# Graph network with edge attention, message passing and normalized node layers

A Trainium2 kernel in raw Bass, and a series of changes to it. Each change is traced through the code, then its result is given.

The kernel runs graph layers over 3125 nodes, padded to 3200, and 50000 edges, padded to 98 groups of 512 that are sorted so that a masked scan along the edges sums each node's segment. Each phase is a `Stage` with its own buffers and semaphores; on exit the semaphores are cleared and freed and all engines meet at a barrier. In an edge phase sync loads indices and edge data, gpsimd gathers table rows by indirect DMA, the tensor engine transposes and multiplies, the vector engine scans, and the scalar engine copies PSUM out for sync to store. Most edge buffers come in two slots chosen by `u`, and semaphore counts that grow with the group number `g` order every reuse of a slot. The first groups are peeled as Python steps so that `first` can leave out waits that have no earlier group.

## The inputs

The reference program's inputs, by name, type and shape:

~~~text
x: float32 [3125, 128]
src: int32 [50000]
dst: int32 [50000]
edge_attr_128: float32 [50000, 128]
edge_attr_4: float32 [50000, 4]
edge_attr_8: float32 [50000, 8]
edge_type_32: int32 [50000]
node_type_16: int32 [3125]
L0_gnn_Wk: float32 [2, 16, 128, 128]
L0_gnn_Wq: float32 [2, 16, 128, 128]
L0_gnn_Wv: float32 [2, 16, 128, 128]
L0_gnn_Wa: float32 [2, 16, 128, 128]
L0_gnn_Watt: float32 [2, 8, 32, 16, 16]
L0_gnn_Wmsg: float32 [2, 8, 32, 16, 16]
L0_gnn_pri: float32 [2, 8, 32]
L0_gnn_skip: float32 [2, 16]
L0_gnn_ln_g: float32 [2, 128]
L0_gnn_ln_b: float32 [2, 128]
L0_gnn_ff_w: float32 [128, 128]
L0_gnn_ff_b: float32 [128]
L1_gnn_We: float32 [128, 128]
L1_gnn_be: float32 [128]
L1_gnn_W1: float32 [256, 128]
L1_gnn_b1: float32 [128]
L1_gnn_W2: float32 [128, 128]
L1_gnn_b2: float32 [128]
L2_gnn_W_up_s: float32 [32, 32]
L2_gnn_W_up_v: float32 [32, 32]
L2_gnn_A1: float32 [8, 64]
L2_gnn_b1: float32 [64]
L2_gnn_A2: float32 [64, 64]
L2_gnn_b2: float32 [64]
L2_gnn_A3: float32 [64, 128]
L2_gnn_W_out_s: float32 [64, 32]
L2_gnn_W_out_v: float32 [64, 32]
L3_gnn_W1: float32 [128, 128]
L3_gnn_b1: float32 [128]
L3_gnn_g1: float32 [128]
L3_gnn_bt1: float32 [128]
L3_gnn_W2: float32 [128, 128]
L3_gnn_b2: float32 [128]
L3_gnn_g2: float32 [128]
L3_gnn_bt2: float32 [128]
~~~

## The kernel

This version passes the check below. Parts that the changes do not touch are left out, as marked.

~~~python
from contextlib import ExitStack
import concourse.bass as bass
import concourse.mybir as mybir
F32, I32, BF16, U8 = mybir.dt.float32, mybir.dt.int32, mybir.dt.bfloat16, mybir.dt.uint8
ALU = mybir.AluOpType
ACT = mybir.ActivationFunctionType
AX = mybir.AxisListType
P = 128
N, E = 3125, 50000
NT = -(-N // P)
NP = NT * P
W = 512
J = W // P
G = 98
EP = G * W
CH = 400
NC = NP // CH
TILES = EP // P
NTYPES, RELS, HEADS, HS, LAYERS = 16, 32, 8, 16, 2
BIG = 1.0e30
FAR = 1.0e6
class Stage:
    def __init__(self, nc, tag):
        self.nc, self.tag = nc, tag
        self.stack = ExitStack()
        self.sems = []
    def sb(self, name, shape, dt=F32):
        return self.stack.enter_context(self.nc.sbuf_tensor(f"{self.tag}_{name}", shape, dt))
    def ps(self, name, shape=(P, W)):
        return self.stack.enter_context(self.nc.psum_tensor(f"{self.tag}_{name}", list(shape), F32))
    def sem(self, name):
        s = self.nc.alloc_semaphore(f"{self.tag}_{name}")
        self.sems.append(s)
        return s
    def block(self):
        return self.stack.enter_context(self.nc.Block())
    def __enter__(self):
        return self
    def __exit__(self, *exc):
        self.stack.close()
        if exc[0] is None:
            self.nc.clear_and_free_semaphores(self.sems)
            self.nc.all_engine_barrier()
        return False
def pairs(eng, step):
    for g in range(4):
        step(g // 2, g % 2)
    with eng.Fori(2, G // 2) as it:
        step(it, 0)
        step(it, 1)
def first(it, u=0, back=1):
    return isinstance(it, int) and 2 * it + u < back
def linked(eng, sem):
    done = [0]
    def link(ins):
        done[0] += 1
        ins.then_inc(sem, 1)
        eng.wait_ge(sem, done[0])
    return link
def constants(nc, K):
    with Stage(nc, "cst") as s:
        made = s.sem("made")
        hid = s.sb("hid", [P, P], I32)
        pid = s.sb("pid", [P, 1], I32)
        hidf = s.sb("hidf", [P, P])
        pidf = s.sb("pidf", [P, 1])
        block = s.block()
        @block.gpsimd
        def _(pool):
            link = linked(pool, made)
            link(nc.gpsimd.memset(K.ident[:, :], 0.0))
# ... lines 72 to 82 left out
            def link(ins):
                done[0] += 1
                ins.then_inc(made, 1)
                dve.wait_ge(made, done[0])
# ... lines 87 to 93 left out
def graph_index(nc, K, D):
    C = EP // P
    with Stage(nc, "idx") as s:
# ... lines 97 to 119 left out
        def _(sp):
# ... lines 121 to 124 left out
            with nc.allow_non_contiguous_dma(reason="one number of each tile"):
                sp.dma_start(D.coarse.rearrange("(t o) -> t o", o=1),
                             D.dst.rearrange("(t c) -> t c", c=P)[:, P - 1:P]).then_inc(coarse_in, 16)
            sp.wait_ge(coarse_in, 16)
            sp.dma_start(coarse_i[:, :], D.coarse.partition_broadcast(P)).then_inc(coarse_in, 16)
            sp.wait_ge(made, 6)
            sp.dma_start(D.same.rearrange("(p c) -> p c", p=P), same8[:, :]).then_inc(back, 16)
            sp.dma_start(D.start_bias.rearrange("(p c) -> p c", p=P), bias[:, :]).then_inc(back, 16)
            sp.dma_start(D.kvrow.rearrange("(p c) -> p c", p=P), row[:, :]).then_inc(back, 16)
            sp.wait_ge(back, 48)
            sp.dma_start(K.same[:, :], D.same.partition_broadcast(P)).then_inc(back, 16)
            sp.wait_ge(made, 24)
            with nc.allow_non_contiguous_dma(reason="one number of each node"):
                sp.dma_start(D.degree.rearrange("(t p) -> p t", p=P), K.degree[:, :]).then_inc(back, 16)
            sp.wait_ge(back, 80)
        @block.gpsimd
        def _(pool):
            nc.gpsimd.iota(node_i[:, :], pattern=[[P, NT]], base=0, channel_multiplier=1).then_inc(fetched, 1)
            pool.wait_ge(made, 12)
            for k in range(2):
                for t in range(NT):
                    nc.gpsimd.indirect_dma_start(
                        fine[:, k, t, :], None, D.dst.rearrange("(t c) -> t c", c=P),
                        bass.IndirectOffsetOnAxis(ap=tile_i[:, k, t:t + 1], axis=0)).then_inc(fine_in, 16)
        @block.vector
        def _(dve):
            link = linked(dve, made)
            dve.wait_ge(loaded, 64)
            link(nc.vector.tensor_tensor(same[:, :], dst[:, :], prev[:, :], ALU.is_equal))
            link(nc.vector.tensor_copy(same8[:, :], same[:, :]))
            link(nc.vector.tensor_scalar(bias[:, :], same[:, :], -1.0, BIG, ALU.add, ALU.mult))
            link(nc.vector.tensor_scalar(row[:, :], src[:, :], RELS, None, ALU.mult))
            link(nc.vector.tensor_tensor(row[:, :], row[:, :], ety[:, :], ALU.add))
            dve.wait_ge(fetched, 1)
            link(nc.vector.tensor_copy(node[:, :], node_i[:, :]))
            dve.wait_ge(coarse_in, 32)
            for k, op in enumerate((ALU.is_le, ALU.is_lt)):
                link(nc.vector.tensor_tensor(cmp[:, :, :],
                                             coarse_i[:, :].unsqueeze(1).broadcast_to([P, NT, TILES]),
                                             node[:, :].unsqueeze(2).broadcast_to([P, NT, TILES]), op))
                link(nc.vector.tensor_reduce(tile_f[:, k, :], cmp[:, :, :], AX.X, ALU.add))
            link(nc.vector.tensor_scalar(tile_f[:, :, :], tile_f[:, :, :], TILES - 1.0, None, ALU.min))
            link(nc.vector.tensor_copy(tile_i[:, :, :], tile_f[:, :, :]))
            dve.wait_ge(fine_in, 2 * NT * 16)
            for k, op in enumerate((ALU.is_le, ALU.is_lt)):
                link(nc.vector.tensor_tensor(cmp[:, :, 0:P], fine[:, k, :, :],
                                             node[:, :].unsqueeze(2).broadcast_to([P, NT, P]), op))
                link(nc.vector.tensor_reduce(within[:, k, :], cmp[:, :, 0:P], AX.X, ALU.add))
            link(nc.vector.scalar_tensor_tensor(count[:, :, :], tile_f[:, :, :], float(P), within[:, :, :], ALU.mult, ALU.add))
            link(nc.vector.tensor_tensor(K.degree[:, :], count[:, 0, :], count[:, 1, :], ALU.subtract))
            link(nc.vector.tensor_scalar(K.has[:, :], K.degree[:, :], 0.0, None, ALU.is_gt))
            link(nc.vector.tensor_scalar(tmp[:, :], count[:, 0, :], -1.0, 0.0, ALU.add, ALU.max))
            link(nc.vector.tensor_copy(K.end[:, :], tmp[:, :]))
            link(nc.vector.scalar_tensor_tensor(start[:, :], K.has[:, :], -FAR, count[:, 1, :], ALU.mult, ALU.add))
            link(nc.vector.tensor_scalar(start[:, :], start[:, :], FAR, None, ALU.add))
            link(nc.vector.tensor_copy(K.start[:, :], start[:, :]))
def clear_edge_rows(nc, D):
    per = EP // P // 8
    with Stage(nc, "clr") as s:
        zeroed, stored = s.sem("zeroed"), s.sem("stored")
        zero = s.sb("zero", [P, per * P])
        block = s.block()
        @block.vector
        def _(dve):
            nc.vector.memset(zero[:, :], 0.0).then_inc(zeroed, 1)
# ... lines 190 to 196 left out
def to_rows(nc, K, tag, x, rows=None, dram=None, width=P, col=0, start=None, limit=None):
    with Stage(nc, tag) as s:
# ... lines 199 to 228 left out
        if start is not None:
            @block.gpsimd
            def _(pool):
                for t in range(NT):
                    if t % J == 0:
                        pool.wait_ge(copied, t // J + 1)
                    nc.gpsimd.indirect_dma_start(dram, bass.IndirectOffsetOnAxis(ap=start[:, t:t + 1], axis=0),
                                                 rows[:, t, :], None, bounds_check=limit,
                                                 oob_is_err=False).then_inc(stored, 16)
                pool.wait_ge(stored, 16 * NT)
def ends(nc, K, D, tag, out, per_head=False):
    src, width = (D.att_sums, P + HEADS) if per_head else (D.sums, P)
    with Stage(nc, tag) as s:
# ... lines 242 to 248 left out
        @block.gpsimd
        def _(pool):
            for t in range(NT):
                nc.gpsimd.indirect_dma_start(rows[:, t, :], None, src,
                                             bass.IndirectOffsetOnAxis(ap=K.end[:, t:t + 1], axis=0)).then_inc(fetched, 16)
        @block.vector
        def _(dve):
# ... lines 256 to 279 left out
        def _(act):
            for k in range(n):
                m = min(NT, k * J + J) - k * J
                act.wait_ge(turned, k + 1)
                nc.scalar.activation(out[:, k * W:k * W + m * P], bank[k % 2][:, 0:m * P], ACT.Copy).then_inc(copied, 1)
def linear(nc, K, tag, out, terms, bias=None, func=ACT.Identity, row_term=None, prepare=None):
    with Stage(nc, tag) as s:
        loaded, summed, done = s.sem("loaded"), s.sem("summed"), s.sem("done")
# ... lines 288 to 295 left out
        def _(sp):
            for i, (wd, _) in enumerate(terms):
                sp.dma_start(w[i][:, :], wd[:, :]).then_inc(loaded, 16)
            if bias is not None:
                sp.dma_start(b[:, :], bias.rearrange("(p o) -> p o", o=1)).then_inc(loaded, 16)
            if row_term is not None:
                sp.dma_start(rw[:, :], row_term[0].rearrange("(o p) -> o p", o=1)).then_inc(loaded, 16)
# ... lines 303 to 316 left out
        def _(act):
            if bias is not None:
                act.wait_ge(loaded, loads)
            for c in range(NC):
                act.wait_ge(summed, c + 1)
                nc.scalar.activation(out[:, c * CH:(c + 1) * CH], acc[c % 2][:, 0:CH], func,
                                     bias=b[:, 0:1] if bias is not None else 0.0).then_inc(done, 1)
def layernorm(nc, K, tag, x, out, gain=None, shift=None, add=None, mix=None):
    with Stage(nc, tag) as s:
# ... lines 326 to 338 left out
        def part(c):
            return slice(c * CH, (c + 1) * CH)
        @block.sync
        def _(sp):
            if affine:
                sp.dma_start(gb[:, 0:1], gain.rearrange("(p o) -> p o", o=1)).then_inc(loaded, 16)
                sp.dma_start(gb[:, 1:2], shift.rearrange("(p o) -> p o", o=1)).then_inc(loaded, 16)
# ... lines 346 to 359 left out
        def _(act):
            if affine:
                act.wait_ge(loaded, 32)
            for c in range(NC + 1):
# ... lines 364 to 368 left out
                if c >= 1:
                    d = c - 1
                    act.wait_ge(varied, c)
                    if d >= 2:
                        act.wait_ge(inverted, d - 1)
                    nc.scalar.activation(sd[:, d % 2, :], var[d % 2][:, 0:CH], ACT.Sqrt, bias=K.eps[:, 0:1]).then_inc(rooted, 1)
        @block.vector
        def _(dve):
# ... lines 377 to 408 left out
def typed_linear(nc, K, tag, x, weights, outs):
    M = len(weights)
    with Stage(nc, tag) as s:
# ... lines 412 to 417 left out
        def _(sp):
            for m in range(M):
                sp.dma_start(w[:, m, :, :], weights[m].rearrange("t d o -> d t o")).then_inc(loaded, 16)
        @block.vector
        def _(dve):
            def chunk(c):
                for t in range(NTYPES):
                    if not (isinstance(c, int) and t < 2):
                        dve.wait_ge(used, c * NTYPES + t - 1)
                    nc.vector.scalar_tensor_tensor(xm[:, t % 2, :], K.ntype[:, bass.ds(c * CH, CH)], float(t),
                                                   x[:, bass.ds(c * CH, CH)], ALU.is_equal, ALU.mult).then_inc(masked, 1)
            chunk(0)
            with dve.Fori(1, NC) as c:
# ... lines 431 to 446 left out
        def _(act):
            with act.Fori(0, NC) as c:
                act.wait_ge(used, (c + 1) * NTYPES)
                for m in range(M):
                    nc.scalar.activation(outs[m][:, bass.ds(c * CH, CH)], acc[m][:, 0:CH], ACT.Copy).then_inc(copied, 1)
def sum_edges(nc, K, D, tag, table=None, linear_in=None):
    with Stage(nc, tag) as s:
# ... lines 454 to 465 left out
        def store(sp, it, u, g):
            sp.wait_ge(copied, g + 1)
            sp.dma_start(sums[bass.ds(g, 1), :, :, :].rearrange("g p j d -> (g p) j d"), out[u][:, :, :]).then_inc(stored[u], 16)
        @block.sync
        def _(sp):
            def step(it, u):
                g = it * 2 + u
                if table is not None:
                    if not first(it, u, 2):
                        sp.wait_ge(msg_in[u], it * 64)
                    sp.dma_start(idx[u][:, :], D.src4[bass.ds(g, 1), :, :].rearrange("g p j -> (g p) j")).then_inc(idx_in[u], 16)
                else:
                    if not first(it, u, 2):
                        sp.wait_ge(scanned, g - 1)
                    sp.dma_start(rows[u][:, :], linear_in[:, bass.ds(g * W, W)]).then_inc(msg_in[u], 16)
                if not first(it, u, 2):
                    store(sp, it, u, g - 2)
# ... lines 483 to 487 left out
        if table is not None:
            @block.gpsimd
            def _(pool):
                def step(it, u):
                    g = it * 2 + u
                    pool.wait_ge(idx_in[u], it * 16 + 16)
                    if not first(it, u, 2):
                        pool.wait_ge(turned, g - 1)
                    pool.sem_inc(began, 1)
                    for j in range(J):
                        nc.gpsimd.indirect_dma_start(rows[u][:, j * P:(j + 1) * P], None, table,
                                                     bass.IndirectOffsetOnAxis(ap=idx[u][:, j:j + 1], axis=0)).then_inc(msg_in[u], 16)
                pairs(pool, step)
        @block.tensor
        def _(pe):
            def step(it, u):
                g = it * 2 + u
                if table is not None:
                    pe.wait_ge(msg_in[u], it * 64 + 64)
                    if not first(it, u, 2):
                        pe.wait_ge(scanned, g - 1)
                    for j in range(J):
                        last = nc.tensor.transpose(msg[u][:, j * P:(j + 1) * P], rows[u][:, j * P:(j + 1) * P], K.ident[:, :])
                    last.then_inc(turned, 1)
                if not first(it, u, 1):
                    turn_back(g - 1, 1 - u, first(it, u, 3))
# ... lines 514 to 524 left out
            def step(it, u):
                g = it * 2 + u
                if table is not None:
                    dve.wait_ge(turned, g + 1)
                    data = msg[u]
                else:
                    dve.wait_ge(msg_in[u], it * 16 + 16)
                    data = rows[u]
                if not first(it, u, 2):
                    dve.wait_ge(turned_back, g - 1)
                if not first(it, u, 1):
                    dve.wait_ge(scanned, g)
                nc.vector.tensor_tensor_scan(run[u][:, :], K.same[:, bass.ds(g * W, W)], data[:, :],
                                             0.0 if first(it, u, 1) else run[1 - u][:, W - 1:W],
                                             ALU.mult, ALU.add).then_inc(scanned, 1)
# ... lines 540 to 542 left out
            def step(it, u):
                g = it * 2 + u
                act.wait_ge(turned_back, g + 1)
                if not first(it, u, 2):
                    act.wait_ge(stored[u], it * 16)
                nc.scalar.activation(out[u][:, :, :].rearrange("p j d -> p (j d)"), back[u][:, :], ACT.Copy).then_inc(copied, 1)
            pairs(act, step)
def relation_table(nc, K, D, tag, layer, key, value):
    Q = 4
    with Stage(nc, tag) as s:
# ... lines 553 to 564 left out
        @block.gpsimd
        def _(pool):
            nc.gpsimd.memset(wk[:, :, :], 0.0).then_inc(zeroed, 1)
            nc.gpsimd.memset(wv[:, :, :], 0.0).then_inc(zeroed, 1)
        @block.sync
        def _(sp):
            for h in range(HEADS):
                sp.dma_start(pri[h * HS:(h + 1) * HS, :], D.L0_gnn_pri[layer, h, :].partition_broadcast(HS)).then_inc(loaded, 16)
            sp.wait_ge(zeroed, 2)
            for h in range(HEADS):
# ... lines 575 to 604 left out
        def _(act):
            def tile(t):
                if not isinstance(t, int):
                    act.wait_ge(product, t * 16)
                nc.scalar.activation(kv[:, 0, :], key[:, bass.ds(t * P, P)], ACT.Copy).then_inc(node_in, 1)
                nc.scalar.activation(kv[:, 1, :], value[:, bass.ds(t * P, P)], ACT.Copy).then_inc(node_in, 1)
                for c in range(8):
                    act.wait_ge(product, t * 16 + 2 * c + 2)
# ... lines 613 to 633 left out
def attention(nc, K, D, tag):
    V = P + HEADS
    with Stage(nc, tag) as s:
# ... lines 637 to 653 left out
        weight = [s.sb(f"weight{u}", [P, W]) for u in range(2)]
        value = [s.sb(f"value{u}", [P, W]) for u in range(2)]
        message = s.sb("message", [P, W])
        run = [s.sb(f"run{u}", [P, W]) for u in range(2)]
        den = [s.sb(f"den{u}", [P, W]) for u in range(2)]
        out = [s.sb(f"out{u}", [P, J, V]) for u in range(2)]
        pq, pk, pv, pshift, pdiff, pback, pden = (s.ps(x) for x in ("pq", "pk", "pv", "pshift", "pdiff", "pback", "pden"))
        rows_d = D.query_rows.rearrange("(g j p) d -> g p j d", j=J, p=P)
        sums = D.att_sums.rearrange("(g j p) d -> g p j d", j=J, p=P)
        kvrow = D.kvrow.rearrange("(g j p) -> g p j", j=J, p=P)
        block = s.block()
        @block.sync
        def _(sp):
            def store(u, g):
                sp.wait_ge(copied, 2 * (g + 1))
                sp.dma_start(sums[bass.ds(g, 1), :, :, :].rearrange("g p j d -> (g p) j d"), out[u][:, :, :]).then_inc(stored[u], 16)
            def step(it, u):
                g = it * 2 + u
                at = sp.snap(g * W) if not isinstance(g, int) else g * W
                if not first(it, u, 2):
                    sp.wait_ge(rows_in[u], it * 64)
                with nc.allow_non_contiguous_dma(reason="one index per partition and tile"):
                    sp.dma_start(idx[u][:, :], kvrow[bass.ds(g, 1), :, :].rearrange("g p j -> (g p) j")).then_inc(idx_in[u], 16)
                if not first(it, u, 2):
                    sp.wait_ge(q_turned, g - 1)
                    sp.wait_ge(largest, g - 1)
                sp.dma_start(query[u][:, :, :], rows_d[bass.ds(g, 1), :, :, :].rearrange("g p j d -> (g p) j d")).then_inc(query_in[u], 16)
                sp.dma_start(bias[u][:, :], D.start_bias[bass.ds(at, W)].partition_broadcast(P)).then_inc(bias_in[u], 16)
                if not first(it, u, 4):
                    store(u, g - 4)
            pairs(sp, step)
            for g in range(G - 4, G):
                store(g % 2, g)
            for u in range(2):
                sp.wait_ge(stored[u], 16 * G // 2)
        @block.gpsimd
        def _(pool):
            def step(it, u):
                g = it * 2 + u
                pool.wait_ge(idx_in[u], it * 16 + 16)
                if not first(it, u, 2):
                    pool.wait_ge(v_turned, g - 1)
                pool.sem_inc(began, 1)
                for j in range(J):
                    nc.gpsimd.indirect_dma_start(rows[u][:, j, :], None, D.table,
                                                 bass.IndirectOffsetOnAxis(ap=idx[u][:, j:j + 1], axis=0)).then_inc(rows_in[u], 16)
            pairs(pool, step)
        @block.tensor
        def _(pe):
            def turn(it, u):
                g = it * 2 + u
                pe.wait_ge(query_in[u], it * 16 + 16)
                if not first(it, u, 1):
                    pe.wait_ge(spread, g)
                for j in range(J):
                    last = nc.tensor.transpose(pq[:, j * P:(j + 1) * P], query[u][:, j, :], K.ident[:, :])
                last.then_inc(q_turned, 1)
                pe.wait_ge(rows_in[u], it * 64 + 64)
                if not first(it, u, 1):
                    pe.wait_ge(multiplied, g)
                for j in range(J):
# ... lines 715 to 731 left out
            def step(it, u, last_group=False):
                g = it * 2 + u
                pe.wait_ge(multiplied, g + 1)
                if not first(it, u, 1):
                    pe.wait_ge(largest, g)
                nc.tensor.matmul(pshift[:, :], K.headsum[:, :], prod[u][:, 0:W], start=True, stop=True).then_inc(edged, 1)
                if not first(it, u, 1):
                    pe.wait_ge(relued, 2 * g)
                nc.tensor.matmul(pdiff[:, :], K.headsum[:, :], prod[u][:, 1:W + 1], start=True, stop=False)
                if not first(it, u, 2):
                    turn_back(u, g - 2, first(it, u, 3))
                if not last_group:
                    turn(it + u, 1 - u)
                pe.wait_ge(largest, g + 1)
                nc.tensor.matmul(pdiff[:, :], K.negid[:, :], b[u][:, :], start=False, stop=True).then_inc(difference, 1)
# ... lines 747 to 759 left out
        def _(dve):
            def accumulate(u, h, early1, early2):
                dve.wait_ge(weighted, 2 * (h + 1))
                dve.wait_ge(v_copied, h + 1)
                if not early1:
                    dve.wait_ge(summed, 2 * h)
                nc.vector.tensor_tensor(message[:, :], value[u][:, :], weight[u][:, :], ALU.mult).then_inc(messaged, 1)
                dve.wait_ge(messaged, h + 1)
                if not early2:
                    dve.wait_ge(turned_back, h - 1)
                nc.vector.tensor_tensor_scan(run[u][:, :], decay[u][:, :], message[:, :],
                                             0.0 if early1 else run[1 - u][:, W - 1:W], ALU.mult, ALU.add).then_inc(summed, 1)
                nc.vector.tensor_tensor_scan(den[u][:, :], decay[u][:, :], weight[u][:, :],
                                             0.0 if early1 else den[1 - u][:, W - 1:W], ALU.mult, ALU.add).then_inc(summed, 1)
            def step(it, u):
                g = it * 2 + u
                dve.wait_ge(q_turned, g + 1)
                if not first(it, u, 2):
                    dve.wait_ge(multiplied, g - 1)
                if not first(it, u, 1):
                    dve.wait_ge(spread, g)
                nc.vector.tensor_tensor_scan(qx[u][:, :], K.same[:, bass.ds(g * W, W)], pq[:, :],
                                             0.0 if first(it, u, 1) else qx[1 - u][:, W - 1:W],
                                             ALU.mult, ALU.add).then_inc(spread, 1)
                if not first(it, u, 2):
                    dve.wait_ge(difference, g - 1)
                if first(it, u, 1):
                    nc.vector.memset(prod[u][:, 0:1], 0.0).then_inc(before, 1)
                else:
                    dve.wait_ge(multiplied, g)
                    nc.vector.tensor_copy(prod[u][:, 0:1], prod[1 - u][:, W:W + 1]).then_inc(before, 1)
                dve.wait_ge(k_turned, g + 1)
                dve.wait_ge(spread, g + 1)
                dve.wait_ge(before, g + 1)
                nc.vector.tensor_tensor(prod[u][:, 1:W + 1], qx[u][:, :], pk[:, :], ALU.mult).then_inc(multiplied, 1)
                if not first(it, u, 2):
                    accumulate(u, g - 2, first(it, u, 3), first(it, u, 4))
                dve.wait_ge(edged, g + 1)
                dve.wait_ge(bias_in[u], it * 16 + 16)
                if not first(it, u, 1):
                    dve.wait_ge(largest, g)
                nc.vector.tensor_tensor_scan(b[u][:, :], pshift[:, :], bias[u][:, :],
                                             0.0 if first(it, u, 1) else b[1 - u][:, W - 1:W],
                                             ALU.max, ALU.add).then_inc(largest, 1)
            pairs(dve, step)
            accumulate(0, G - 2, False, False)
            accumulate(1, G - 1, False, False)
        @block.scalar
        def _(act):
            def copy_out(u, h, early):
                act.wait_ge(turned_back, h + 1)
                if not early:
                    act.wait_ge(stored[u], (h // 2) * 16 if isinstance(h, int) else 0)
                nc.scalar.activation(out[u][:, :, 0:P], pback[:, :].rearrange("p (j d) -> p j d", j=J), ACT.Copy).then_inc(copied, 1)
                nc.scalar.activation(out[u][:, :, P:V], pden[:, 0:J * HEADS].rearrange("p (j d) -> p j d", j=J), ACT.Copy).then_inc(copied, 1)
            def step(it, u):
                g = it * 2 + u
                act.wait_ge(v_turned, g + 1)
                if not first(it, u, 2):
                    act.wait_ge(messaged, g - 1)
                nc.scalar.activation(value[u][:, :], pv[:, :], ACT.Copy).then_inc(v_copied, 1)
                if not first(it, u, 2):
                    if not first(it, u, 4):
                        act.wait_ge(stored[u], (it - 1) * 16)
                    copy_out(u, g - 2, True)
                act.wait_ge(difference, g + 1)
                if not first(it, u, 1):
                    act.wait_ge(weighted, 2 * g)
                nc.scalar.activation(up[:, :], pdiff[:, :], ACT.Relu).then_inc(relued, 1)
                nc.scalar.activation(down[:, :], pdiff[:, :], ACT.Relu, scale=-1.0).then_inc(relued, 1)
                if not first(it, u, 2):
                    act.wait_ge(summed, 2 * (g - 1))
                act.wait_ge(relued, 2 * g + 1)
                nc.scalar.activation(decay[u][:, :], up[:, :], ACT.Exp, scale=-1.0).then_inc(weighted, 1)
                act.wait_ge(relued, 2 * g + 2)
                nc.scalar.activation(weight[u][:, :], down[:, :], ACT.Exp, scale=-1.0).then_inc(weighted, 1)
            pairs(act, step)
            copy_out(0, G - 2, False)
            copy_out(1, G - 1, False)
def mix_with_input(nc, K, D, tag, layer, new, old, out):
    with Stage(nc, tag) as s:
        loaded, gated, hot, spread_, lit, done, mixed = (
            s.sem(x) for x in ("loaded", "gated", "hot", "spread", "lit", "done", "mixed"))
        skip = s.sb("skip", [NTYPES, 1])
        gate = s.sb("gate", [NTYPES, 1])
        gates = s.sb("gates", [NTYPES, P])
        onehot = s.sb("onehot", [NTYPES, NP])
        lifted = s.sb("lifted", [P, 2, CH])
        diff = s.sb("diff", [P, 2, CH])
        alpha = [s.ps(f"alpha{i}") for i in range(2)]
        block = s.block()
        @block.sync
        def _(sp):
            sp.dma_start(skip[:, :], D.L0_gnn_skip[layer, :].rearrange("(p o) -> p o", o=1)).then_inc(loaded, 16)
        @block.tensor
        def _(pe):
            pe.wait_ge(hot, 2)
            for c in range(NC):
                if c >= 2:
                    pe.wait_ge(mixed, 2 * (c - 1))
                nc.tensor.matmul(alpha[c % 2][:, 0:CH], gates[:, :], onehot[:, c * CH:(c + 1) * CH], start=True, stop=True).then_inc(spread_, 1)
        @block.scalar
        def _(act):
            act.wait_ge(loaded, 16)
            nc.scalar.activation(gate[:, :], skip[:, :], ACT.Sigmoid).then_inc(gated, 1)
            for c in range(NC):
                if c >= 2:
                    act.wait_ge(mixed, 2 * (c - 1))
                nc.scalar.activation(lifted[:, c % 2, :], new[:, c * CH:(c + 1) * CH], ACT.Silu).then_inc(lit, 1)
        @block.vector
        def _(dve):
            dve.wait_ge(gated, 1)
            nc.vector.tensor_copy(gates[:, :], gate[:, :].broadcast_to([NTYPES, P])).then_inc(hot, 1)
            nc.vector.tensor_scalar(onehot[:, :], K.ntype[0:NTYPES, :], K.pid[0:NTYPES, 0:1], None, ALU.is_equal).then_inc(hot, 1)
            for c in range(NC):
                part = slice(c * CH, (c + 1) * CH)
                dve.wait_ge(lit, c + 1)
                if c >= 2:
                    dve.wait_ge(done, c - 1)
                nc.vector.tensor_tensor(diff[:, c % 2, :], lifted[:, c % 2, :], old[:, part], ALU.subtract).then_inc(mixed, 1)
                dve.wait_ge(spread_, c + 1)
                dve.wait_ge(mixed, 2 * c + 1)
                nc.vector.tensor_tensor(diff[:, c % 2, :], diff[:, c % 2, :], alpha[c % 2][:, 0:CH], ALU.mult).then_inc(mixed, 1)
                dve.wait_ge(mixed, 2 * c + 2)
                nc.vector.tensor_tensor(out[:, part], diff[:, c % 2, :], old[:, part], ALU.add).then_inc(done, 1)
# ... lines 885 to 888 left out
        def _(dve):
            nc.vector.tensor_tensor(out[:, :], a[:, :], b[:, :], op or ALU.add)
def degree_scale(nc, K, D):
    with Stage(nc, "deg") as s:
# ... lines 893 to 896 left out
        def _(sp):
            sp.dma_start(deg[:, :], D.degree.partition_broadcast(P)).then_inc(loaded, 16)
        @block.scalar
        def _(act):
            act.wait_ge(loaded, 16)
            nc.scalar.activation(deg[:, :], deg[:, :], ACT.Sqrt, bias=K.ones[:, 0:1]).then_inc(rooted, 1)
        @block.vector
        def _(dve):
            dve.wait_ge(rooted, 1)
            nc.vector.reciprocal(K.isd[:, :], deg[:, :]).then_inc(made, 1)
def batch_norm(nc, K, D, tag, sums, own, bias, gain, shift, out, relu):
    with Stage(nc, tag) as s:
        loaded, made, squared, rooted = (s.sem(x) for x in ("loaded", "made", "squared", "rooted"))
# ... lines 910 to 915 left out
        def _(sp):
            for i, v in enumerate((bias, gain, shift)):
                sp.dma_start(cols[:, i:i + 1], v.rearrange("(p o) -> p o", o=1)).then_inc(loaded, 16)
        @block.vector
        def _(dve):
# ... lines 921 to 933 left out
            link(nc.vector.tensor_scalar(y[:, :], y[:, :], st[:, 4:5], cols[:, 2:3], ALU.mult, ALU.add))
            nc.vector.tensor_scalar(out[:, :], y[:, :], 0.0 if relu else -3.0e38, None, ALU.max).then_inc(squared, 1)
        @block.scalar
        def _(act):
            act.wait_ge(made, 8)
            nc.scalar.activation(st[:, 2:3], st[:, 1:2], ACT.Sqrt, scale=1.0 / N, bias=K.eps[:, 0:1]).then_inc(rooted, 1)
def message_weights(nc, K, D, up, down):
    c = 1.0 / (10.0 * (2 * 32) ** 0.5)
    with Stage(nc, "mwt") as s:
# ... lines 943 to 945 left out
        @block.gpsimd
        def _(pool):
            for m in (*up, *down, *tmp):
                nc.gpsimd.memset(m[:, :], 0.0).then_inc(zeroed, 1)
# ... lines 950 to 973 left out
def messages(nc, K, D, tag, down):
    with Stage(nc, tag) as s:
# ... lines 976 to 1002 left out
        EIN = 6 * 16
        @block.sync
        def _(sp):
            sp.dma_start(a1[:, :], D.L2_gnn_A1).then_inc(loaded, 16)
            sp.dma_start(a2[:, 0:64], D.L2_gnn_A2).then_inc(loaded, 16)
            sp.dma_start(bb[:, 0:1], D.L2_gnn_b1.rearrange("(p o) -> p o", o=1)).then_inc(loaded, 16)
            sp.dma_start(bb[:, 1:2], D.L2_gnn_b2.rearrange("(p o) -> p o", o=1)).then_inc(loaded, 16)
            for k, which in enumerate(((0, 2, 2, 2), (1, 1, 1, 1), (3, 3, 3, 3))):
                for n, w in enumerate(which):
                    sp.dma_start(a3[k][:, n * 32:(n + 1) * 32], D.L2_gnn_A3[:, w * 32:(w + 1) * 32]).then_inc(loaded, 16)
            def store(u, g):
                sp.wait_ge(copied, g + 1)
                sp.dma_start(sums[bass.ds(g, 1), :, :, :].rearrange("g p j d -> (g p) j d"), out[u][:, :, :]).then_inc(stored[u], 16)
            def step(it, u):
                g = it * 2 + u
                at = sp.snap(g * W) if not isinstance(g, int) else g * W
                if not first(it, u, 2):
                    sp.wait_ge(rows_in[u], it * 64)
                sp.dma_start(idx[u][:, :], D.src4[bass.ds(g, 1), :, :].rearrange("g p j -> (g p) j")).then_inc(idx_in[u], 16)
                if not first(it, u, 2):
                    sp.wait_ge(graded, 3 * (g - 1))
                sp.dma_start(ef[u][:, :], D.ea8[:, bass.ds(at, W)]).then_inc(edge_in[u], 16)
                sp.dma_start(ya[u][:, :], D.ea4[0, bass.ds(at, W)].partition_broadcast(P)).then_inc(edge_in[u], 16)
                for n in range(4):
                    sp.dma_start(yb[u][n * 32:(n + 1) * 32, :],
                                 D.ea4[n, bass.ds(at, W)].partition_broadcast(32)).then_inc(edge_in[u], 16)
                if not first(it, u, 2):
                    store(u, g - 2)
            pairs(sp, step)
            store(0, G - 2)
            store(1, G - 1)
            for u in range(2):
                sp.wait_ge(stored[u], 16 * G // 2)
        @block.gpsimd
        def _(pool):
            def step(it, u):
                g = it * 2 + u
                pool.wait_ge(idx_in[u], it * 16 + 16)
                if not first(it, u, 2):
                    pool.wait_ge(turned, 2 * (g - 1))
                pool.sem_inc(began, 1)
                for j in range(J):
                    nc.gpsimd.indirect_dma_start(rows[u][:, j, :], None, D.utable,
                                                 bass.IndirectOffsetOnAxis(ap=idx[u][:, j:j + 1], axis=0)).then_inc(rows_in[u], 16)
            pairs(pool, step)
        @block.tensor
        def _(pe):
            pe.wait_ge(loaded, 16 * 16)
            pe.wait_ge(zeroed, 1)
            def radial_weights(it, u):
                g = it * 2 + u
                pe.wait_ge(edge_in[u], it * EIN + EIN)
                if not first(it, u, 1):
                    pe.wait_ge(lit, 2 * g)
                nc.tensor.matmul(ph[0:64, :], a1[:, :], ef[u][:, :], start=True, stop=True).then_inc(hidden, 1)
                pe.wait_ge(lit, 2 * g + 1)
                nc.tensor.matmul(ph[:, :], a2[:, :], h1[:, :], start=True, stop=True).then_inc(hidden, 1)
                pe.wait_ge(rows_in[u], it * 64 + 64)
                for k in range(2):
# ... lines 1062 to 1085 left out
            def step(it, u):
                g = it * 2 + u
                radial_weights(it, u)
                if not first(it, u, 2):
                    turn_back(u, g - 2, first(it, u, 3))
                if not first(it, u, 1):
                    map_products(1 - u, g - 1, first(it, u, 2))
# ... lines 1093 to 1097 left out
        def _(act):
            act.wait_ge(loaded, 16 * 16)
            def step(it, u):
                g = it * 2 + u
                act.wait_ge(hidden, 2 * g + 1)
                nc.scalar.activation(h1[:, :], ph[0:64, :], ACT.Silu, bias=bb[:, 0:1]).then_inc(lit, 1)
                act.wait_ge(hidden, 2 * g + 2)
                if not first(it, u, 1):
                    act.wait_ge(radial, 3 * g)
                nc.scalar.activation(h2[:, :], ph[0:64, :], ACT.Silu, bias=bb[:, 1:2]).then_inc(lit, 1)
                for k in range(2):
                    act.wait_ge(turned, 2 * g + k + 1)
                    if not first(it, u, 1):
                        act.wait_ge(multiplied, 3 * g)
                    nc.scalar.activation(un[k][:, :], pu[k][:, :], ACT.Copy).then_inc(upcopied, 1)
                if not first(it, u, 2):
                    copy_out(u, g - 2, it)
            def copy_out(u, h, it):
                act.wait_ge(turned_back, h + 1)
                if not (isinstance(it, int) and it < 2):
                    act.wait_ge(stored[u], (it - 1) * 16)
                nc.scalar.activation(out[u][:, :, :].rearrange("p j d -> p (j d)"), pback[:, :], ACT.Copy).then_inc(copied, 1)
# ... lines 1120 to 1123 left out
        def _(dve):
            nc.vector.memset(a2[:, 64:P], 0.0).then_inc(zeroed, 1)
            def scan(u, g, early):
                dve.wait_ge(mapped, g + 1)
                if not early:
                    dve.wait_ge(scanned, g)
                nc.vector.tensor_tensor_scan(run[u][:, :], K.same[:, bass.ds(g * W, W)], pm[:, :],
                                             0.0 if early else run[1 - u][:, W - 1:W], ALU.mult, ALU.add).then_inc(scanned, 1)
            def step(it, u):
                g = it * 2 + u
                dve.wait_ge(edge_in[u], it * EIN + EIN)
                for k, y in enumerate((ya, yb, yb)):
                    dve.wait_ge(radial, 3 * g + k + 1)
                    if not first(it, u, 1):
                        dve.wait_ge(multiplied, 3 * g - 2 + k)
                    nc.vector.tensor_tensor(graded_[k][:, :], pr[k][:, :], y[u][:, :], ALU.mult).then_inc(graded, 1)
                if not first(it, u, 1):
                    if not first(it, u, 3):
                        dve.wait_ge(turned_back, g - 2)
                    scan(1 - u, g - 1, first(it, u, 2))
                for k in range(3):
                    dve.wait_ge(graded, 3 * g + k + 1)
                    dve.wait_ge(upcopied, 2 * g + 1 + k % 2)
                    if not first(it, u, 1):
                        dve.wait_ge(mapped, g)
                    nc.vector.tensor_tensor(prod[k][:, :], graded_[k][:, :], un[k % 2][:, :], ALU.mult).then_inc(multiplied, 1)
# ... lines 1150 to 1154 left out
def build(nc, D, out):
    def dram(name, shape, dt=F32):
        return nc.dram_tensor(name, shape, dt).ap()
# ... lines 1158 to 1168 left out
    K = Names()
    with ExitStack() as stack:
        def sb(name, shape, dt=F32, st=stack):
            return st.enter_context(nc.sbuf_tensor(name, shape, dt))
# ... lines 1173 to 1232 left out
def load_nodes(nc, K, D, h):
    with Stage(nc, "ldn") as s:
# ... lines 1235 to 1238 left out
        def _(sp):
            sp.dma_start(nt[:, :], D.ntype.partition_broadcast(P)).then_inc(loaded, 16)
            sp.dma_start(K.x[:, :], D.x).then_inc(loaded, 16)
            sp.dma_start(h[:, :], D.x).then_inc(loaded, 16)
            sp.wait_ge(loaded, 48)
        @block.vector
        def _(dve):
            dve.wait_ge(loaded, 48)
            nc.vector.tensor_copy(K.ntype[:, :], nt[:, :]).then_inc(cast, 1)
def relu_bias(nc, K, tag, x, bias):
    with Stage(nc, tag) as s:
        loaded, done = s.sem("loaded"), s.sem("done")
# ... lines 1251 to 1253 left out
        def _(sp):
            sp.dma_start(b[:, :], bias.rearrange("(p o) -> p o", o=1)).then_inc(loaded, 16)
        @block.vector
        def _(dve):
            dve.wait_ge(loaded, 16)
            nc.vector.tensor_scalar(x[:, :], x[:, :], b[:, 0:1], 0.0, ALU.add, ALU.max).then_inc(done, 1)
# ... lines 1260 to 1267 left out
        def _(sp):
            sp.dma_start(out[0:full * P, :].rearrange("(t p) d -> p t d", p=P), rows[:, 0:full, :]).then_inc(stored, 16)
            sp.dma_start(out[full * P:N, :], rows[0:N - full * P, full, :]).then_inc(stored, 16)
            sp.wait_ge(stored, 32)
_WEIGHTS = ['L0_gnn_Wk', 'L0_gnn_Wq', 'L0_gnn_Wv', 'L0_gnn_Wa', 'L0_gnn_Watt', 'L0_gnn_Wmsg', 'L0_gnn_pri', 'L0_gnn_skip',
# ... lines 1273 to 1276 left out
def kernel(**inputs):
# ... lines 1278 to 1280 left out
    def padded(a, n, fill=0):
        wide = np.full(a.shape[:-1] + (n,), fill, a.dtype)
        wide[..., :a.shape[-1]] = a
        return wide
# ... lines 1285 to 1296 left out
    D = Names()
    for name, a in arrays.items():
        ap = nc.dram_tensor(f"in_{name}", a.shape, mybir.dt.from_np(a.dtype), kind="ExternalInput").ap()
        D.__dict__[name] = ap
    D.l3 = [(D.L3_gnn_W1, D.L3_gnn_b1, D.L3_gnn_g1, D.L3_gnn_bt1), (D.L3_gnn_W2, D.L3_gnn_b2, D.L3_gnn_g2, D.L3_gnn_bt2)]
    out = nc.dram_tensor("out", (N, P), F32, kind="ExternalOutput").ap()
# ... lines 1303 to 1306 left out
~~~

## The check

Each version is built for the chip and then run in the instruction-level simulator with its race detector on. The run must end, and the outputs must be finite and agree with the reference within bounds. A version can fail by a data race (a PSUM bank conflict among them), a semaphore race, a deadlock, NaN or inf, wrong values, a read of memory that it has not written, or a refusal by the build. The simulator fills memory that was never written with NaN and refuses most reads of bytes that still belong to an earlier tile.

## Change 1, to the kernel above

This one passes the check and is taken as given; some later changes start from it.

~~~diff
--- before.py
+++ after.py
@@ -681,7 +681,11 @@
                 sp.dma_start(bias[u][:, :], D.start_bias[bass.ds(at, W)].partition_broadcast(P)).then_inc(bias_in[u], 16)
                 if not first(it, u, 4):
                     store(u, g - 4)
-            pairs(sp, step)
+            for g in range(4):
+                step(g // 2, g % 2)
+            with sp.Fori(2, G // 2) as it:
+                step(it, 0)
+                step(it, 1)
             for g in range(G - 4, G):
                 store(g % 2, g)
             for u in range(2):
~~~

## Change 2, on top of change 1

~~~diff
--- before.py
+++ after.py
@@ -676,9 +676,10 @@
                     sp.dma_start(idx[u][:, :], kvrow[bass.ds(g, 1), :, :].rearrange("g p j -> (g p) j")).then_inc(idx_in[u], 16)
                 if not first(it, u, 2):
                     sp.wait_ge(q_turned, g - 1)
+                sp.dma_start(query[u][:, :, :], rows_d[bass.ds(g, 1), :, :, :].rearrange("g p j d -> (g p) j d")).then_inc(query_in[u], 16)
+                if not first(it, u, 2):
                     sp.wait_ge(largest, g - 1)
-                sp.dma_start(query[u][:, :, :], rows_d[bass.ds(g, 1), :, :, :].rearrange("g p j d -> (g p) j d")).then_inc(query_in[u], 16)
-                sp.dma_start(bias[u][:, :], D.start_bias[bass.ds(at, W)].partition_broadcast(P)).then_inc(bias_in[u], 16)
+                sp.dma_start(bias[u][:, :], D.start_bias[bass.ds(g * W, W)].partition_broadcast(P)).then_inc(bias_in[u], 16)
                 if not first(it, u, 4):
                     store(u, g - 4)
             for g in range(4):
@@ -697,7 +698,7 @@
                 pool.wait_ge(idx_in[u], it * 16 + 16)
                 if not first(it, u, 2):
                     pool.wait_ge(v_turned, g - 1)
-                pool.sem_inc(began, 1)
+                pool.wait_ge(idx_in[u], 16)
                 for j in range(J):
                     nc.gpsimd.indirect_dma_start(rows[u][:, j, :], None, D.table,
                                                  bass.IndirectOffsetOnAxis(ap=idx[u][:, j:j + 1], axis=0)).then_inc(rows_in[u], 16)
~~~

In `attention`, the `query[u]` load moves ahead of the wait on `largest`, the `bias[u]` load is sliced at `g * W`, and the gpsimd step waits on `idx_in[u]` where it incremented `began`. Two things are to be checked: whether `q_turned` alone orders the reload of `query[u]` after its last read, and whether the gathers start only once `idx[u]` is loaded and `rows[u]` is free.

`query[u]` is read by the four transposes in `turn`, and `last.then_inc(q_turned, 1)` sits on the fourth. The tensor engine page of the Trainium skill states that matmuls complete in program order, and a transpose is one, so a count means that all four have read. With one count a group, `sp.wait_ge(q_turned, g - 1)` includes group g - 2, the previous user of the slot. `largest` counts the scans that read `bias[u]`, and that load still stands behind it. The sync waits keep their order, so no circle is added, and `g * W` is the product `at` holds.

`pool.wait_ge(idx_in[u], it * 16 + 16)` is still the first line of the gpsimd step's waits, so the wait for 16 after it is already met. `idx[u]` is reloaded only at `it * 64` counts of `rows_in[u]`, when its four gathers have landed. `v_turned` rises once a group, as `act.wait_ge(v_turned, g + 1)` shows, so `g - 1` includes group g - 2, and `rows[u]` is free. No printed line waits on `began`, so no printed wait misses its increment.

Verdict: it passes the check.

Result: the version passed the check.

## Change 3, on top of change 1

This one passes the check and is taken as given; later changes start from it.

~~~diff
--- before.py
+++ after.py
@@ -43,9 +43,9 @@
             self.nc.all_engine_barrier()
         return False
 def pairs(eng, step):
-    for g in range(4):
-        step(g // 2, g % 2)
-    with eng.Fori(2, G // 2) as it:
+    step(0, 0)
+    step(0, 1)
+    with eng.Fori(1, G // 2) as it:
         step(it, 0)
         step(it, 1)
 def first(it, u=0, back=1):
@@ -805,7 +805,13 @@
                 nc.vector.tensor_tensor_scan(b[u][:, :], pshift[:, :], bias[u][:, :],
                                              0.0 if first(it, u, 1) else b[1 - u][:, W - 1:W],
                                              ALU.max, ALU.add).then_inc(largest, 1)
-            pairs(dve, step)
+            step(0, 0)
+            step(0, 1)
+            step(1, 0)
+            step(1, 1)
+            with dve.Fori(2, G // 2) as it:
+                step(it, 0)
+                step(it, 1)
             accumulate(0, G - 2, False, False)
             accumulate(1, G - 1, False, False)
         @block.scalar
@@ -837,7 +843,13 @@
                 nc.scalar.activation(decay[u][:, :], up[:, :], ACT.Exp, scale=-1.0).then_inc(weighted, 1)
                 act.wait_ge(relued, 2 * g + 2)
                 nc.scalar.activation(weight[u][:, :], down[:, :], ACT.Exp, scale=-1.0).then_inc(weighted, 1)
-            pairs(act, step)
+            step(0, 0)
+            step(0, 1)
+            step(1, 0)
+            step(1, 1)
+            with act.Fori(2, G // 2) as it:
+                step(it, 0)
+                step(it, 1)
             copy_out(0, G - 2, False)
             copy_out(1, G - 1, False)
 def mix_with_input(nc, K, D, tag, layer, new, old, out):
~~~

## Change 4, on top of change 3

~~~diff
--- before.py
+++ after.py
@@ -669,16 +669,16 @@
                 sp.dma_start(sums[bass.ds(g, 1), :, :, :].rearrange("g p j d -> (g p) j d"), out[u][:, :, :]).then_inc(stored[u], 16)
             def step(it, u):
                 g = it * 2 + u
-                at = sp.snap(g * W) if not isinstance(g, int) else g * W
                 if not first(it, u, 2):
                     sp.wait_ge(rows_in[u], it * 64)
                 with nc.allow_non_contiguous_dma(reason="one index per partition and tile"):
                     sp.dma_start(idx[u][:, :], kvrow[bass.ds(g, 1), :, :].rearrange("g p j -> (g p) j")).then_inc(idx_in[u], 16)
                 if not first(it, u, 2):
                     sp.wait_ge(q_turned, g - 1)
+                sp.dma_start(query[u][:, :, :], rows_d[bass.ds(g, 1), :, :, :].rearrange("g p j d -> (g p) j d")).then_inc(query_in[u], 16)
+                if not first(it, u, 2):
                     sp.wait_ge(largest, g - 1)
-                sp.dma_start(query[u][:, :, :], rows_d[bass.ds(g, 1), :, :, :].rearrange("g p j d -> (g p) j d")).then_inc(query_in[u], 16)
-                sp.dma_start(bias[u][:, :], D.start_bias[bass.ds(at, W)].partition_broadcast(P)).then_inc(bias_in[u], 16)
+                sp.dma_start(bias[u][:, :], D.start_bias[bass.ds(g * W, W)].partition_broadcast(P)).then_inc(bias_in[u], 16)
                 if not first(it, u, 4):
                     store(u, g - 4)
             for g in range(4):
~~~

In the sync step of `attention`, the snapped `at` is removed, the `bias[u]` load is sliced at `g * W`, and the `query[u]` load moves ahead of the wait on `largest`. Two things are to be checked: whether `g * W` selects the right part of `D.start_bias` for every group inside the loop, and whether `q_turned` alone orders the reload of `query[u]` after its last read.

In the sync step `g` is `it * 2 + u`, and the removed `at` was the product `g * W`, used by the `bias[u]` load, which now spells it out. The peeled groups slice at 0, 512, 1024 and 1536. The loop runs `it` from 2 to 48, so its slices start at 2048 and end with 49664 + 512 = 50176, which is `EP`. `sum_edges` uses the same form on the sync queue in `linear_in[:, bass.ds(g * W, W)]`, so each group gets its own 512 values.

The transposes in `turn` read `query[u][:, j, :]` for four `j`, and the fourth raises `q_turned`. By the tensor engine page of the Trainium skill, matmuls complete in program order, so that count covers all four reads. Group 4 waits for 3, which means groups 0, 1 and 2 have been turned, and group 2 was the last in slot 0. `largest` counts the scans `b[u]`, which read `pshift` and `bias[u]`; the `bias[u]` load stays behind that wait. The sync waits follow each other as in the version it starts from, and both reloads are ordered.

Verdict: it passes the check.

Result: the version passed the check.

## Change 5, on top of change 3

~~~diff
--- before.py
+++ after.py
@@ -40,7 +40,6 @@
         self.stack.close()
         if exc[0] is None:
             self.nc.clear_and_free_semaphores(self.sems)
-            self.nc.all_engine_barrier()
         return False
 def pairs(eng, step):
     step(0, 0)
@@ -843,13 +842,7 @@
                 nc.scalar.activation(decay[u][:, :], up[:, :], ACT.Exp, scale=-1.0).then_inc(weighted, 1)
                 act.wait_ge(relued, 2 * g + 2)
                 nc.scalar.activation(weight[u][:, :], down[:, :], ACT.Exp, scale=-1.0).then_inc(weighted, 1)
-            step(0, 0)
-            step(0, 1)
-            step(1, 0)
-            step(1, 1)
-            with act.Fori(2, G // 2) as it:
-                step(it, 0)
-                step(it, 1)
+            pairs(act, step)
             copy_out(0, G - 2, False)
             copy_out(1, G - 1, False)
 def mix_with_input(nc, K, D, tag, layer, new, old, out):
~~~

`Stage.__exit__` no longer calls `all_engine_barrier` after `clear_and_free_semaphores`, and the scalar block of `attention` calls `pairs(act, step)` in place of its four written-out steps and loop. Two things are to be checked: whether no engine can use a semaphore of the next `Stage` before its clearing is complete, and whether the wait on `stored[u]` for `(it - 1) * 16` is right for groups 2 and 3.

`Stage.__exit__` closes the stack, which ends the block, and then calls `self.nc.clear_and_free_semaphores(self.sems)`. A freed semaphore is available to the next stage's `alloc_semaphore`. The architecture page of the Trainium skill states that each engine has its own instruction stream and that engines synchronize only through semaphores. The clear runs in one engine's stream, and the other engines go from the finished block into the next stage with no wait on it.

In `graph_index` the vector engine begins with `dve.wait_ge(loaded, 64)`, the counts of four DMAs at 16 each. Sync can start them while the clear of the reused semaphore is still to come. An increment that lands before the clear is wiped out, 48 remain, and the wait for 64 is never met. The increments of `loaded` race with the clear.

The scalar block is sound: groups 2 and 3 run in the loop with `it` 1, `act.wait_ge(stored[u], (it - 1) * 16)` asks for 0, and `copy_out(u, g - 2, True)` skips its own wait on `stored[u]`. The stage boundary is what breaks.

Verdict: it fails with a semaphore race.

Result: the version failed with a semaphore race.

~~~text
SemaphoreRace: SP (I-103) increments semaphore 100:idx_loaded from 0 to 16 but is not ordered after Pool (I-99), which cleared it: on hardware the increment may land before that and be discarded.
~~~
